# Double-buffering the first message pass beside the sort, and deepening the one-hot operand rings in the adjacency build

A Trainium2 kernel in raw Bass, reviewed for correctness before it was run.

## The reference

~~~python
import numpy as np
import jax
import jax.numpy as jnp
def _softmax(x, axis=-1):
    return jax.nn.softmax(x, axis=axis)
def _gelu(x):
    return jax.nn.gelu(x, approximate=True)
def _silu(x):
    return jax.nn.silu(x)
def _sigmoid(x):
    return jax.nn.sigmoid(x)
def _layernorm(x, axis=-1, eps=1e-05):
    m = jnp.mean(x, axis=axis, keepdims=True)
    v = jnp.var(x, axis=axis, keepdims=True)
    return (x - m) / jnp.sqrt(v + eps)
def _scatter_add(tgt, idx, src, axis=0):
    return tgt.at[idx].add(src)
def _segment_sum(src, seg, n):
    return jax.ops.segment_sum(src, seg, n)
kernel_name = 'mk_gnn_resnorm_d2_gnn_r8_d932fc'
def setup_inputs(seed: int=0):
    np.random.seed(seed)
    _w = jnp.asarray
    def _rec_inputs():
        import jax
        import jax.numpy as jnp
        _gk = jax.random.key(seed)
        x = -0.0003713 + 1 * jax.random.normal(jax.random.fold_in(_gk, 1), (12500, 128), jnp.float32)
        _s = jax.random.randint(jax.random.fold_in(_gk, 2), (100000,), 0, 12500, jnp.int32)
        _d = jax.random.randint(jax.random.fold_in(_gk, 3), (100000,), 0, 12500, jnp.int32)
        _loop = jnp.arange(12500, dtype=jnp.int32)
        src = jnp.concatenate([_s, _d, _loop])
        dst = jnp.concatenate([_d, _s, _loop])
        _o = jnp.argsort(dst, stable=True)
        src = src[_o]
        dst = dst[_o]
        edge_type_9 = jax.random.randint(jax.random.fold_in(_gk, 12), (212500,), 0, 9, jnp.int32)
        return (x, src, dst, edge_type_9)
    x, src, dst, edge_type_9 = _rec_inputs()
    def _L0_gnn_setup():
        import jax, jax.numpy as jnp
        import numpy as np
        N_NODES = 12500
        N_EDGES = 75000
        H = 128
        NUM_STEPS = 5
        key = jax.random.key(seed)
        ks = jax.random.split(key, 8)
        s = 0.05
        return {'x': jax.random.normal(ks[0], (N_NODES, H), dtype=jnp.float32), 'edge_index': jax.random.randint(ks[1], (2, N_EDGES), 0, N_NODES, dtype=jnp.int64), 'W_msg': jax.random.normal(ks[2], (H, H), dtype=jnp.float32) * s, 'b_msg': jax.random.normal(ks[3], (H,), dtype=jnp.float32) * s, 'W_ih': jax.random.normal(ks[4], (3 * H, H), dtype=jnp.float32) * s, 'W_hh': jax.random.normal(ks[5], (3 * H, H), dtype=jnp.float32) * s, 'b_ih': jax.random.normal(ks[6], (3 * H,), dtype=jnp.float32) * s, 'b_hh': jax.random.normal(ks[7], (3 * H,), dtype=jnp.float32) * s}
    _L0_gnn_all = _L0_gnn_setup()
    _L0_gnn_in = {k: v for k, v in _L0_gnn_all.items() if k in ('W_msg', 'b_msg', 'W_ih', 'W_hh', 'b_ih', 'b_hh')}
    del _L0_gnn_all
    def _L1_gnn_setup():
        import jax, jax.numpy as jnp
        import numpy as np
        NUM_EDGE_TYPES = 8
        HIDDEN = 128
        N_NODES = 6250
        N_EDGES = 75000
        def _gru_cell(x, h, W_ih, W_hh, b_ih, b_hh):
            H = h.shape[-1]
            gi = x @ W_ih.T + b_ih
            gh = h @ W_hh.T + b_hh
            i_r, i_z, i_n = (gi[:, :H], gi[:, H:2 * H], gi[:, 2 * H:])
            h_r, h_z, h_n = (gh[:, :H], gh[:, H:2 * H], gh[:, 2 * H:])
            r = jax.nn.sigmoid(i_r + h_r)
            z = jax.nn.sigmoid(i_z + h_z)
            n = jnp.tanh(i_n + r * h_n)
            return (1.0 - z) * n + z * h
        key = jax.random.key(seed)
        ks = jax.random.split(key, 10)
        H = HIDDEN
        h = jax.random.normal(ks[0], (N_NODES, H), dtype=jnp.float32)
        edge_index = jax.random.randint(ks[1], (2, N_EDGES), 0, N_NODES, dtype=jnp.int32)
        edge_type = jax.random.randint(ks[2], (N_EDGES,), 0, NUM_EDGE_TYPES + 1, dtype=jnp.int32)
        s = 1.0 / np.sqrt(H)
        W_msg = jax.random.uniform(ks[3], (H, H), jnp.float32, -s, s)
        b_msg = jax.random.uniform(ks[4], (H,), jnp.float32, -s, s)
        edge_embed = jax.random.normal(ks[5], (NUM_EDGE_TYPES + 1, H), dtype=jnp.float32)
        W_ih = jax.random.uniform(ks[6], (3 * H, H), jnp.float32, -s, s)
        W_hh = jax.random.uniform(ks[7], (3 * H, H), jnp.float32, -s, s)
        b_ih = jax.random.uniform(ks[8], (3 * H,), jnp.float32, -s, s)
        b_hh = jax.random.uniform(ks[9], (3 * H,), jnp.float32, -s, s)
        return {'h': h, 'edge_index': edge_index, 'edge_type': edge_type, 'num_nodes': N_NODES, 'W_msg': W_msg, 'b_msg': b_msg, 'edge_embed': edge_embed, 'W_ih': W_ih, 'W_hh': W_hh, 'b_ih': b_ih, 'b_hh': b_hh}
    _L1_gnn_all = _L1_gnn_setup()
    _L1_gnn_in = {k: v for k, v in _L1_gnn_all.items() if k in ('W_msg', 'b_msg', 'edge_embed', 'W_ih', 'W_hh', 'b_ih', 'b_hh')}
    del _L1_gnn_all
    return {'x': x, 'src': src, 'dst': dst, 'edge_type_9': edge_type_9, 'L0_gnn_W_msg': _L0_gnn_in['W_msg'], 'L0_gnn_b_msg': _L0_gnn_in['b_msg'], 'L0_gnn_W_ih': _L0_gnn_in['W_ih'], 'L0_gnn_W_hh': _L0_gnn_in['W_hh'], 'L0_gnn_b_ih': _L0_gnn_in['b_ih'], 'L0_gnn_b_hh': _L0_gnn_in['b_hh'], 'L1_gnn_W_msg': _L1_gnn_in['W_msg'], 'L1_gnn_b_msg': _L1_gnn_in['b_msg'], 'L1_gnn_edge_embed': _L1_gnn_in['edge_embed'], 'L1_gnn_W_ih': _L1_gnn_in['W_ih'], 'L1_gnn_W_hh': _L1_gnn_in['W_hh'], 'L1_gnn_b_ih': _L1_gnn_in['b_ih'], 'L1_gnn_b_hh': _L1_gnn_in['b_hh']}
def reference(x, src, dst, edge_type_9, L0_gnn_W_msg, L0_gnn_b_msg, L0_gnn_W_ih, L0_gnn_W_hh, L0_gnn_b_ih, L0_gnn_b_hh, L1_gnn_W_msg, L1_gnn_b_msg, L1_gnn_edge_embed, L1_gnn_W_ih, L1_gnn_W_hh, L1_gnn_b_ih, L1_gnn_b_hh):
    import jax
    import jax.numpy as jnp
    def _L0_gnn_ref(x, edge_index, W_msg, b_msg, W_ih, W_hh, b_ih, b_hh):
        import jax, jax.numpy as jnp
        import numpy as np
        N_NODES = 12500
        N_EDGES = 75000
        H = 128
        NUM_STEPS = 5
        num_nodes = x.shape[0]
        row, col = (edge_index[0], edge_index[1])
        def step(h, _):
            messages = h[col] @ W_msg.T + b_msg
            agg = jax.ops.segment_sum(messages, row, num_segments=num_nodes)
            gi = agg @ W_ih.T + b_ih
            gh = h @ W_hh.T + b_hh
            i_r, i_z, i_n = jnp.split(gi, 3, axis=-1)
            h_r, h_z, h_n = jnp.split(gh, 3, axis=-1)
            r = jax.nn.sigmoid(i_r + h_r)
            z = jax.nn.sigmoid(i_z + h_z)
            n = jnp.tanh(i_n + r * h_n)
            h_new = (1.0 - z) * n + z * h
            return (h_new, None)
        h, _ = jax.lax.scan(step, x, None, length=NUM_STEPS)
        return h
    def _L1_gnn_ref(h, edge_index, edge_type, num_nodes, W_msg, b_msg, edge_embed, W_ih, W_hh, b_ih, b_hh):
        import jax, jax.numpy as jnp
        import numpy as np
        NUM_EDGE_TYPES = 8
        HIDDEN = 128
        N_NODES = 6250
        N_EDGES = 75000
        def _gru_cell(x, h, W_ih, W_hh, b_ih, b_hh):
            H = h.shape[-1]
            gi = x @ W_ih.T + b_ih
            gh = h @ W_hh.T + b_hh
            i_r, i_z, i_n = (gi[:, :H], gi[:, H:2 * H], gi[:, 2 * H:])
            h_r, h_z, h_n = (gh[:, :H], gh[:, H:2 * H], gh[:, 2 * H:])
            r = jax.nn.sigmoid(i_r + h_r)
            z = jax.nn.sigmoid(i_z + h_z)
            n = jnp.tanh(i_n + r * h_n)
            return (1.0 - z) * n + z * h
        src = edge_index[0]
        dst = edge_index[1]
        src_h = h[src] @ W_msg.T + b_msg
        emb = edge_embed[jnp.clip(edge_type, 0, NUM_EDGE_TYPES)]
        msg = src_h + emb
        messages = jax.ops.segment_sum(msg, dst, num_segments=num_nodes)
        h_new = _gru_cell(messages, h[:num_nodes], W_ih, W_hh, b_ih, b_hh)
        result = jnp.zeros_like(h).at[:num_nodes].set(h_new)
        return result
    edge_index = jnp.stack([src, dst])
    x = _layernorm(x + _L0_gnn_ref(x, edge_index, L0_gnn_W_msg, L0_gnn_b_msg, L0_gnn_W_ih, L0_gnn_W_hh, L0_gnn_b_ih, L0_gnn_b_hh), axis=-1)
    x = _layernorm(x + _L1_gnn_ref(x, edge_index, edge_type_9, 12500, L1_gnn_W_msg, L1_gnn_b_msg, L1_gnn_edge_embed, L1_gnn_W_ih, L1_gnn_W_hh, L1_gnn_b_ih, L1_gnn_b_hh), axis=-1)
    return x
_drawn_inputs = setup_inputs
def setup_inputs(seed=0):
    import zlib
    import numpy as np
    out = dict(_drawn_inputs(seed))
    spreads = {}
    factors = {'L1_gnn_b_ih': 7.033, 'L1_gnn_b_hh': 8.0}
    for name, (base, spread) in spreads.items():
        noise = np.random.default_rng([zlib.crc32(name.encode()), seed]).standard_normal(out[name].shape)
        drawn = base * np.exp(spread * noise) if base else spread * noise
        out[name] = jnp.asarray(drawn.astype(out[name].dtype))
    for name, factor in factors.items():
        out[name] = (out[name] * factor).astype(out[name].dtype)
    return out
~~~

## The kernel before

This version passed the check below.

Parts that the change does not touch are left out, as marked.

~~~python
from contextlib import ExitStack
import concourse.bass as bass
from concourse import mybir
ALU = mybir.AluOpType
ACT = mybir.ActivationFunctionType
AX = mybir.AxisListType
F32 = mybir.dt.float32
F16 = mybir.dt.float16
F8 = mybir.dt.float8e4
I32 = mybir.dt.int32
U32 = mybir.dt.uint32
NODES = 12500
EDGES = 212500
H = 128
TYPES = 9
TC = 12
NT = 125
NTILES = NODES // NT
WT = 4
WN = NT * WT
WINDOWS = NODES // WN
EC = 125
CHUNKS = EDGES // EC
STEPS = 5
EPS = 1e-5
FAR = 1 << 20
def general_path(nc, x, src, dst, etype, W0, W1, b0, b1, bm0, bm1, emb, out):
    with ExitStack() as ctx:
        def sb(name, shape, dt=F32):
            return ctx.enter_context(nc.sbuf_tensor(name, shape, dt))
        def psum(name, shape, dt=F32):
            return ctx.enter_context(nc.psum_tensor(name, shape, dt))
        def sem(name):
            return ctx.enter_context(nc.semaphore(name))
        rows = nc.dram_tensor("state", [NODES, H], F32, kind="Internal").ap()
        sums = nc.dram_tensor("edge_sums", [NODES, H + TC], F32, kind="Internal").ap()
# ... lines 37 to 126 left out
        with nc.Block() as block:
# ... lines 128 to 131 left out
            def _(dve):
                dve.wait_ge(iota_ready, 1)
                dve.tensor_copy(iota_t[:, :], iota_i[0:EC, 0:TC]).then_inc(vc, 1)
                dve.wait_ge(vc, 8)
        def take(eng, sem, n=1):
# ... lines 137 to 143 left out
        def sum_edges(layer, in_sb, out_sb):
            with nc.Block() as block:
                @block.sync
                def _(sp):
                    by_tile = sums.rearrange("(a p) f -> a p f", p=NT)
                    with sp.Fori(0, NTILES // 4) as a:
                        for t in range(4):
                            sp.dma_start(by_tile[a * 4 + t], zeros[:, :]).then_inc(zeroed, 16)
                        take(sp, zeroed, 64)
                    sp.sem_inc(sums_clear, 1)
                @block.gpsimd
                def _(pool):
                    take(pool, sums_clear)
                    with pool.Fori(0, CHUNKS):
                        take(pool, idx_pool, 2)
                        pool.indirect_dma_start(msg_rows[:, :], None, rows,
                                                bass.IndirectOffsetOnAxis(ap=in_row[:, :], axis=0)).then_inc(msg_in, 16)
                        pool.indirect_dma_start(acc[:, :], None, sums,
                                                bass.IndirectOffsetOnAxis(ap=out_row[:, :], axis=0)).then_inc(acc_in, 16)
                        take(pool, acc_done, 2)
                        pool.indirect_dma_start(sums, bass.IndirectOffsetOnAxis(ap=write_row[:, :], axis=0),
                                                acc[:, :], None, bounds_check=NODES - 1, oob_is_err=False).then_inc(scattered, 16)
                        pool.wait_ge(scattered, 16)
                        pool.inc_swdge_sem([msg_in, acc_in, scattered], [16, 16, 16], mode="sub")
                        pool.sem_inc(idx_used, 1)
                @block.vector
                def _(dve):
                    dve.sem_inc(idx_used, 1)
                    with dve.Fori(0, CHUNKS) as c:
                        take(dve, idx_used)
                        dve.tensor_copy(out_f[:, :], out_sb[:, bass.ds(c, 1)]).then_inc(idx_pe, 1)
                        dve.tensor_copy(in_row[:, :], in_sb[:, bass.ds(c, 1)]).then_inc(idx_pool, 1)
                        dve.tensor_copy(out_row[:, :], out_sb[:, bass.ds(c, 1)]).then_inc(idx_pool, 1)
                        if layer:
                            dve.tensor_scalar(msg[:, H:H + TC], iota_t[:, :], typ_f[:, bass.ds(c, 1)], None, ALU.is_equal).then_inc(dve_own, 1)
                        else:
                            dve.tensor_scalar(msg[:, H:H + TC], iota_t[:, :], 0.0, None, ALU.is_equal).then_inc(dve_own, 1)
                        take(dve, bcast)
                        dve.tensor_scalar(same[:, :], banks[0][0:EC, 0:EC], out_f[:, :], None, ALU.is_equal).then_inc(dve_own, 1)
                        dve.wait_ge(dve_own, 2)
                        dve.tensor_tensor(scrap[:, :], same[:, :], lower[:, :], ALU.mult).then_inc(dve_own, 1)
# ... lines 185 to 194 left out
                        dve.wait_ge(acc_in, 16)
                        dve.tensor_tensor(acc[:, :], acc[:, :], banks[1][0:EC, 0:H + TC], ALU.add).then_inc(acc_done, 1)
                    take(dve, idx_used)
                @block.tensor
                def _(pe):
                    with pe.Fori(0, CHUNKS):
                        take(pe, idx_pe)
                        pe.transpose(banks[0][0:EC, 0:EC], out_f[:, 0:1].to_broadcast([EC, EC]), ident[0:EC, 0:EC]).then_inc(bcast, 1)
                        take(pe, same_ready)
                        pe.matmul(banks[1][0:EC, 0:H + TC], same[:, :], msg[:, :], start=True, stop=True).then_inc(sel_done, 1)
        (win_in, h_in, res_in, turned, s_done, agg_ps, agg_sb, gates_ps, rz_done, pre_n, n_done, new_done, back_ps,
         var_done, std_done, rows_done, stored) = (sem(n) for n in
# ... lines 207 to 210 left out
        def gru(L, residual, result):
            with nc.Block() as block:
# ... lines 213 to 223 left out
                def _(pe):
                    with pe.Fori(0, WINDOWS):
# ... lines 226 to 234 left out
                        pe.matmul(banks[2][:, 0:WN], w_sb[:, L, 0:H], sT[:, :], start=True, stop=False)
                        pe.matmul(banks[2][:, 0:WN], emb_sb[:, L, :], cT[:, :], start=False, stop=True).then_inc(agg_ps, 1)
                        take(pe, agg_sb)
                        for g in range(2):
                            pe.matmul(banks[3 + g][:, 0:WN], w_ih(L, g), agg[:, :], start=True, stop=False)
                            pe.matmul(banks[3 + g][:, 0:WN], w_hh(L, g), hT[:, :], start=False, stop=True)
                        pe.matmul(banks[5][:, 0:WN], w_ih(L, 2), agg[:, :], start=True, stop=True)
                        pe.matmul(banks[6][:, 0:WN], w_hh(L, 2), hT[:, :], start=True, stop=True).then_inc(gates_ps, 1)
                        take(pe, new_done)
                        for t in range(WT):
# ... lines 245 to 258 left out
                def _(dve):
                    with dve.Fori(0, WINDOWS):
                        take(dve, turned)
                        dve.tensor_copy(sT[:, :], banks[0][:, 0:WN])
                        dve.tensor_copy(hT[:, :], banks[7][:, 0:WN])
                        dve.tensor_copy(cT[:, :], banks[1][0:TC, 0:WN]).then_inc(s_done, 1)
                        take(dve, agg_ps)
                        dve.tensor_copy(agg[:, :], banks[2][:, 0:WN]).then_inc(agg_sb, 1)
# ... lines 267 to 285 left out
                        for t in range(WT):
                            last = dve.bn_stats(stats[:, t, :], res[:, t, :])
                        last.then_inc(dve_own, 1)
                        take(dve, dve_own)
                        for t in range(WT):
                            last = dve.bn_aggr(mv[:, t, :], stats[:, t, :])
                        last.then_inc(dve_own, 1)
                        take(dve, dve_own)
                        dve.tensor_scalar(var[:, :], mv[:, :, 1], EPS, None, ALU.add).then_inc(var_done, 1)
# ... lines 295 to 297 left out
                        for t in range(WT):
                            last = dve.tensor_scalar(new_rows[:, t, :], res[:, t, :], mv[:, t, 0:1], rstd[:, t:t + 1],
                                                     ALU.subtract, ALU.mult)
                        last.then_inc(rows_done, 1)
        with nc.Fori(0, STEPS - 1):
            sum_edges(0, dst_sb, src_sb)
# ... lines 304 to 308 left out
P = 128
COLS = 2048
KEYS = P * COLS
ROWS = KEYS // P
RUN = 16
BLOCKS = WINDOWS * NTILES
HALF = BLOCKS // 2
CODE_SHIFT, FROM_SHIFT, TO_SHIFT = 20, 13, 4
PAD_CODE = 2008
JOB_COLS = -(-BLOCKS // P)
EXTRA = JOB_COLS
JC = JOB_COLS + 1
WJ = NTILES + WT
TILE = 512
LOW = 2048.0
# ... lines 324 to 328 left out
def find_jobs(nc, f, src, dst, etype, xT):
    with ExitStack() as ctx:
        def sb(name, shape, dt=F32):
            return ctx.enter_context(nc.sbuf_tensor(name, shape, dt))
        def sem(name):
            return ctx.enter_context(nc.semaphore(name))
        banks = [ctx.enter_context(nc.psum_tensor(f"sort_bank{i}", [P, 512], F32)) for i in range(8)]
        bufs = [sb("keys_a", [P, COLS]), sb("keys_b", [P, COLS])]
        making = ExitStack()
        def made(name, dt=F32):
            return making.enter_context(nc.sbuf_tensor(name, [EC, CHUNKS], dt))
        lane = sb("lane", [P, 1], I32)
        bits = sb("bits", [P, 8], I32)
        sign = sb("sign", [P, 9])
        flip = sb("flip", [P, 8])
        x_win, ones_row, minus = sb("x_win", [H, WN]), sb("ones_row", [1, NT]), sb("minus_ident", [NT, NT], F16)
        msg_bank = banks[7]
        raw = [made(n, I32) for n in ("raw_from", "raw_to", "raw_kind")]
        fl = [made(f"fl{i}") for i in range(8)]
        integer, low = made("integer", I32), made("low", I32)
        keys_d = nc.dram_tensor("sorted_keys", [ROWS + 1, P], F32, kind="Internal").ap()
        firsts_d = nc.dram_tensor("first_keys", [ROWS], F32, kind="Internal").ap()
        edges_in, own, sign_ready = sem("edges_in"), sem("own"), sem("sign_ready")
        to_pe, on_psum, off_psum = sem("to_pe"), sem("on_psum"), sem("off_psum")
        x_in, x_used, first_made, first_high, first_rest, bank_free = (
            sem(n) for n in ("x_in", "x_used", "first_made", "first_high", "first_rest", "bank_free"))
        key_u = bufs[0][:, :].bitcast(U32)
        with nc.Block() as block:
            @block.sync
            def _(sp):
                for t, d in zip(raw, (dst, src, etype)):
                    sp.dma_start(t[:, :], d).then_inc(edges_in, 16)
                sp.wait_ge(edges_in, 48)
            @block.gpsimd
            def _(pool):
                pool.iota(lane[:, :], [[1, 1]], base=0, channel_multiplier=1).then_inc(sign_ready, 1)
                pool.memset(bufs[0][:, :].bitcast(I32), PAD_CODE << CODE_SHIFT).then_inc(sign_ready, 1)
                pool.wait_ge(sign_ready, 2)
                pool.memset(f.msgs0[96:P, :, :, :], 0.0)
            @block.vector
            def _(dve):
# ... lines 370 to 412 left out
        NAT = COLS.bit_length() - 1
        ALL = KEYS.bit_length() - 1
        BANK = 512
# ... lines 416 to 418 left out
        with nc.Block() as block:
# ... lines 420 to 467 left out
                        step(dve.tensor_tensor(o[:, :, 0, :], v[:, :, 0, :], v[:, :, 1, :], ALU.min),
                             dve.tensor_tensor(o[:, :, 1, :], v[:, :, 0, :], v[:, :, 1, :], ALU.max))
                        cur = 1 - cur
                sorted_in.append(cur)
            def sources():
                cur = (NAT - 1) * NAT // 2 % 2
                for k in range(NAT, ALL + 1):
                    cur = 1 - cur
                    if k > NAT:
                        yield cur
                        cur = 1 - cur
                        cur = (cur + k - NAT) % 2
                        yield cur
                        cur = 1 - cur
                    cur = (cur + NAT) % 2
            def of_window(half, w):
                return f.msgs0[0:NT, bass.ds(w * WT, WT), half, :]
            @block.sync
            def _(sp):
                sp.sem_inc(x_used, 1)
                with sp.Fori(0, WINDOWS) as w:
                    take(sp, x_used)
                    sp.dma_start(x_win[:, :], xT[:, bass.ds(w * WN, WN)]).then_inc(x_in, 16)
                take(sp, x_used)
            @block.tensor
            def _(pe):
                with pe.Fori(0, WINDOWS) as w:
                    take(pe, x_in, 16)
                    take(pe, bank_free)
                    for t in range(WT):
                        out = msg_bank[0:NT, t * H:(t + 1) * H]
                        pe.matmul(out, x_win[:, t * NT:(t + 1) * NT], f.w[:, 0, 0:H], start=t == 0, stop=False, skip_group_check=True)
                        ins = pe.matmul(out, ones_row[:, :], f.b_msg[0:1, 0, :], start=False, stop=True, skip_group_check=True)
                    ins.then_inc(first_made, 1)
                    take(pe, first_high)
                    pe.sem_inc(x_used, 1)
                    pe.matmul(msg_bank[0:NT, :], minus[:, :], of_window(0, w), start=False, stop=True,
                              skip_group_check=True).then_inc(first_rest, 1)
                take(pe, bank_free)
                for turn, cur in enumerate(sources()):
                    for b in range(4):
                        pe.wait_ge(to_pe, turn * 4 + b + 1)
                        for i in range(4 * b, 4 * b + 4):
                            ins = pe.transpose(banks[b][:, (i % 4) * P:(i % 4 + 1) * P], bufs[cur][:, i * P:(i + 1) * P], f.ident[:, :])
                        ins.then_inc(on_psum, 1)
            @block.scalar
            def _(act):
                act.sem_inc(bank_free, 1)
                by_tile = msg_bank[0:NT, :].rearrange("p (t f) -> p t f", t=WT)
                with act.Fori(0, WINDOWS) as w:
                    take(act, first_made)
                    act.copy(of_window(0, w), by_tile).then_inc(first_high, 1)
                    take(act, first_rest)
                    act.activation(of_window(1, w), by_tile, ACT.Copy, scale=LOW).then_inc(bank_free, 1)
                for turn, cur in enumerate(sources()):
                    for b in range(4):
                        act.wait_ge(on_psum, turn * 4 + b + 1)
                        act.copy(bufs[1 - cur][:, b * BANK:(b + 1) * BANK], banks[b][:, :]).then_inc(off_psum, 1)
        f.keys, f.spare = bufs[sorted_in[0]], bufs[1 - sorted_in[0]]
        f.keys_d, f.firsts_d = keys_d, firsts_d
        cut_jobs(nc, f, sem, sb, banks)
def block_code(dve, step, number, neg, tmp, out):
    step(dve.tensor_scalar(neg, number, float(HALF), None, ALU.is_lt))
    step(dve.tensor_scalar(tmp, number, -1.0, float(HALF - 1), ALU.mult, ALU.add))
    step(dve.tensor_scalar(number, number, -float(HALF), None, ALU.add))
    step(dve.tensor_tensor(out, number, tmp, ALU.max))
    step(dve.scalar_tensor_tensor(out=out, in0=neg, scalar=2048.0, in1=out, op0=ALU.mult, op1=ALU.add))
    step(dve.tensor_scalar(out, out, 8.0, None, ALU.add))
def cut_jobs(nc, f, sem, sb, banks):
# ... lines 537 to 560 left out
    with nc.Block() as block:
        @block.sync
        def _(sp):
# ... lines 564 to 567 left out
            sp.wait_ge(stored, 48)
            sp.dma_start(firsts[:, :], f.firsts_d.rearrange("(a b) -> a b", a=1).to_broadcast([P, ROWS])).then_inc(firsts_in, 16)
            flat = f.keys_d.rearrange("a b -> (a b)")
            sp.dma_start(shifted[:, :], flat[RUN:RUN + KEYS].rearrange("(p c) -> p c", p=P)).then_inc(shifted_in, 16)
            sp.wait_ge(shifted_in, 16)
        @block.gpsimd
        def _(pool):
# ... lines 575 to 580 left out
            def gather(out, index, sem_in):
                pool.indirect_dma_start(out, None, f.keys_d, bass.IndirectOffsetOnAxis(ap=index, axis=0)).then_inc(sem_in, 16)
            for c in range(JC):
                gather(row_a[:, c, :], rows_i[:, 0, c:c + 1], rows_in)
# ... lines 585 to 659 left out
        def _(pe):
            m = 0
            for i in range(3):
                pe.wait_ge(fields, i + 1)
                for c0 in range(0, JC, 4):
# ... lines 665 to 669 left out
                    m += 1
            pe.matmul(banks[7][0:1, 0:2], f.ones[:, 0:1], sums[:, :], start=True, stop=True).then_inc(total, 1)
        @block.scalar
        def _(act):
            m = 0
            for i, out in enumerate((f.job_from, f.job_to, f.job_kind)):
                for c0 in range(0, JC, 4):
                    width = (min(c0 + 4, JC) - c0) * P
                    act.wait_ge(turned, m + 1)
                    act.activation(out[:, c0 * P:c0 * P + width], banks[m % 7][:, 0:width], ACT.Copy,
                                   bias=-1.0 if i == 0 else 0.0).then_inc(moved, 1)
                    m += 1
                    if m % -(-JC // 4) == 0:
                        act.wait_ge(moved, m)
                        act.sem_inc(field_used, 1)
GROUP = WT
GROUPS = NTILES // GROUP
LOAD = 10
LOADS = NTILES // LOAD
SLOTS = 5
BATCH = 8
WORDS = TILE // 4
def windows_of(a):
    return a.rearrange("(w t p) f -> w p t f", t=WT, p=NT)
def network(nc, f, x, xT, out):
    with ExitStack() as ctx:
        def sb(name, shape, dt=F32):
            return ctx.enter_context(nc.sbuf_tensor(name, shape, dt))
        def sem(name):
            return ctx.enter_context(nc.semaphore("net_" + name))
        banks = [ctx.enter_context(nc.psum_tensor(f"net_bank{i}", [P, TILE], F32)) for i in range(4)]
        pair = [ctx.enter_context(nc.psum_tensor(f"net_pair{i}", [P, 2, TILE], F32)) for i in range(2)]
        halves = [[p[:, i, :] for i in range(2)] for p in pair]
        sums_ps, gates_ps = (banks[0:2], halves[0]), banks[2:4] + halves[1]
        msg_ps, turn_ps = gates_ps[0], gates_ps[1]
        msgs = [f.msgs0, sb("messages1", [P, NTILES, 2, H], F16)]
        h, agg, high = sb("h_win", [H, WN]), sb("agg_win", [H, WN]), sb("high_win", [H, WN])
# ... lines 707 to 719 left out
        state_d = nc.dram_tensor("state_T", [H, NODES], F32, kind="Internal").ap()
        rows_d = nc.dram_tensor("normed_rows", [NODES, H], F32, kind="Internal").ap()
        def window(a, w):
            return a[:, bass.ds(w * WN, WN)]
        def pe_messages(pe, Lm, of):
            for t in range(WT):
                ins = pe.matmul(msg_ps[0:NT, t * H:(t + 1) * H], of[:, t * NT:(t + 1) * NT], f.w[:, Lm, 0:H], start=True, stop=True)
            ins.then_inc(msg_done, 1)
        def by_tile(ps):
            return ps[0:NT, :].rearrange("p (t f) -> p t f", t=WT)
        def dve_messages(dve, Lm, to, w):
            take(dve, msg_done)
            dve.drain()
            dve.tensor_tensor(msg[:, :, :], by_tile(msg_ps), f.b_msg[0:NT, Lm, :].unsqueeze(1).to_broadcast([NT, WT, H]), ALU.add).then_inc(msg_ready, 1)
            take(dve, high_ready)
            dve.tensor_tensor(rest[:, :, :], msg[:, :, :], to[0:NT, bass.ds(w * WT, WT), 0, :], ALU.subtract).then_inc(rest_ready, 1)
        def act_messages(act, to, w, then=None):
            take(act, msg_ready)
            act.copy(to[0:NT, bass.ds(w * WT, WT), 0, :], msg[:, :, :]).then_inc(high_ready, 1)
            if then:
                then()
# ... lines 741 to 791 left out
        def dve_residual(dve, bank):
            take(dve, back_done)
            take(dve, res_in, 16)
            dve.tensor_tensor(msg[:, :, :], res[:, :, :], by_tile(bank), ALU.add).then_inc(own, 1)
        def dve_stats(dve):
            take(dve, own)
            for t in range(WT):
                last = dve.bn_stats(stats[:, t, :], msg[:, t, :])
            last.then_inc(own, 1)
        def dve_variance(dve):
            take(dve, own)
            for t in range(WT):
                last = dve.bn_aggr(mv[:, t, :], stats[:, t, :])
            last.then_inc(own, 1)
            take(dve, own)
            dve.tensor_scalar(var[:, :], mv[:, :, 1], EPS, None, ALU.add).then_inc(var_ready, 1)
# ... lines 808 to 811 left out
        def dve_normed(dve):
# ... lines 813 to 815 left out
            for t in range(WT):
                last = dve.tensor_scalar(rows[:, t, :], msg[:, t, :], mv[:, t, 0:1], rstd[:, t:t + 1], ALU.subtract, ALU.mult)
            last.then_inc(rows_ready, 1)
        def act_norm(act):
            take(act, var_ready)
            act.activation(std[:, :], var[:, :], ACT.Sqrt).then_inc(std_ready, 1)
        def act_sums(act, parity):
            take(act, sums_done)
            act.copy(high[:, :], sums_ps[parity][0][:, 0:WN]).then_inc(high_out, 1)
        def dve_sums(dve, parity):
            take(dve, high_out)
            dve.scalar_tensor_tensor(out=agg[:, :], in0=sums_ps[parity][1][:, 0:WN], scalar=1.0 / LOW, in1=high[:, :],
                                     op0=ALU.mult, op1=ALU.add).then_inc(agg_ready, 1)
        def advance(now, after_it, norm):
            Lm = 1 if norm else 0
            with nc.Block() as block:
# ... lines 832 to 880 left out
                def _(act):
                    def load_state(w):
                        act.dma_start(h[:, :], window(state_d, w)).then_inc(h_in, 16)
                        if norm:
                            act.dma_start(res[:, :, :], windows_of(x)[w]).then_inc(res_in, 16)
                    def post(w, last=False):
                        def move():
                            act.dma_start(window(state_d, w), new[:, :]).then_inc(state_out, 16)
# ... lines 889 to 919 left out
                    with dve.Fori(0, WINDOWS // 2) as pair:
                        post(pair * 2)
                        dve_sums(dve, 1)
                        post(pair * 2 + 1)
                        dve_sums(dve, 0)
                    post(WINDOWS - 1)
        def build_and_advance():
            with ExitStack() as building:
                def sb(name, shape, dt=F32):
                    return building.enter_context(nc.sbuf_tensor(name, shape, dt))
                col_i = sb("col_i", [P, TILE], I32)
                col = sb("col", [P, TILE], F16)
                col_b = sb("col_b", [P, P, BATCH], F16)
                from_w = sb("from_w", [P, WJ], F16)
                to_f, kind_f = sb("to_f", [P, WJ]), sb("kind_f", [P, WJ])
                hot_from = [sb(f"hot_from{i}", [P, P, BATCH], F16) for i in range(3)]
                hot_to = [sb(f"hot_to{i}", [P, TILE], F16) for i in range(BATCH)]
                strip = [sb(f"strip{i}", [P, GROUP * WORDS], U32) for i in range(SLOTS)]
                group_msgs = [sb(f"group_msgs{i}", [P, GROUP, 2, H], F16) for i in range(SLOTS)]
                (iota_in, b_own, hot_ready, hot_free, pair_ready, strip_ready, strip_free, strip_seen, summed, rz_done,
                 rz_taken, n_done) = (sem(n) for n in (
                    "iota_in", "b_own", "hot_ready", "hot_free", "pair_ready", "strip_ready", "strip_free", "strip_seen", "summed",
                    "rz_done", "rz_taken", "n_done"))
                pair_free = [sem("pair_free0"), sem("pair_free1")]
                strip_out, group_in = ([sem(f"{n}{i}") for i in range(SLOTS)] for n in ("strip_out", "group_in"))
                jobs = [(i, c) for i in range(WT) for c in (i, WT + i)] + [(i, WT + i) for i in range(WT, NTILES)]
                firsts = [n for n, (slot, _) in enumerate(jobs) if slot % 2 == 0 and (n == 0 or jobs[n - 1][0] != slot)]
                PAIRS_BEHIND = 3
                def says(u):
                    last = (firsts + [WJ])[u + 1] - 1 - BATCH
                    if last < 0:
                        return last // 2 + 1
                    return max(v for v in range(len(firsts)) if firsts[v] <= last) + 1
                def used_before(u):
                    return says(u) - (says(u - 1) if u else -PAIRS_BEHIND - 1)
                batches = WJ // BATCH
                ring = [b % 2 for b in range(batches - 1)] + [2]
                BEHIND = 2
                PE_RZ, PE_N, PE_MSG = 1, 5, 12
                ACT_RZ, ACT_N, ACT_MSG = 2, 7, 13
                DVE_RZ, DVE_N, DVE_NEW, DVE_MSG = 4, 7, 9, 15
                with nc.Block() as block:
                    @block.gpsimd
                    def _(pool):
                        pool.iota(col_i[:, :], [[1, TILE]], base=0, channel_multiplier=0).then_inc(iota_in, 1)
                    @block.vector
                    def _(dve):
                        def window_jobs(w, post):
                            dve.drain()
                            for out, jobs_of in ((from_w, f.job_from), (kind_f, f.job_kind), (to_f, f.job_to)):
                                dve.tensor_copy(out[:, 0:WT], jobs_of[:, bass.ds(w * WT + EXTRA * P, WT)])
                                last = dve.tensor_copy(out[:, WT:WJ], jobs_of[:, bass.ds(w * NTILES, NTILES)])
                            last.then_inc(b_own, 1)
                            take(dve, b_own)
                            for n, (slot, c) in enumerate(jobs):
                                b, i = divmod(n, BATCH)
                                if i == 0:
                                    cols = slice(b * BATCH, (b + 1) * BATCH)
                                    dve.tensor_tensor(hot_from[ring[b]][:, :, :], col_b[:, :, :],
                                                      from_w[:, cols].unsqueeze(1).to_broadcast([P, P, BATCH]), ALU.is_equal)
                                if n in firsts and used_before(firsts.index(n)):
                                    take(dve, hot_free, used_before(firsts.index(n)))
                                dve.tensor_scalar(hot_to[i][:, WN:TILE], col[:, 0:TC], kind_f[:, c:c + 1], None, ALU.is_equal)
                                dve.tensor_scalar(hot_to[i][:, 0:WN], col[:, 0:WN], to_f[:, c:c + 1], None, ALU.is_equal).then_inc(hot_ready, 1)
                                if slot % GROUP == GROUP - 1 and (n == WJ - 1 or jobs[n + 1][0] != slot) and post:
                                    after(slot // GROUP, w - 1)
                        def after(g, w):
                            if g == 0:
                                dve_sums(dve, 0)
                            if g == DVE_RZ:
                                take(dve, rz_ready)
                                dve.sem_inc(rz_taken, 1)
                            if g == DVE_N:
                                take(dve, n_done)
                                dve_candidate(dve, 0, *gates_ps[0:2])
                            if g == DVE_NEW:
                                dve_new(dve)
                            if g == DVE_MSG:
                                dve_messages(dve, 0, msgs[1], w)
                                take(dve, state_out, 16)
                        take(dve, iota_in)
                        dve.tensor_copy(col[:, :], col_i[:, :])
                        dve.tensor_copy(col_b[:, :, :], col_i[:, 0:P].unsqueeze(2).to_broadcast([P, P, BATCH])).then_inc(b_own, 1)
                        take(dve, b_own)
                        dve.sem_inc(hot_free, PAIRS_BEHIND)
# ... lines 1005 to 1009 left out
                            after(g, WINDOWS - 1)
                    @block.tensor
                    def _(pe):
                        def tiles(g):
                            for n, (slot, c) in enumerate(jobs):
                                if slot // GROUP != g:
                                    continue
                                b, i = divmod(c, BATCH)
                                half = slot // 2 % 2
                                out = pair[half][:, slot % 2, :]
                                start = n == 0 or jobs[n - 1][0] != slot
                                stop = n == WJ - 1 or jobs[n + 1][0] != slot
                                if start and slot % 2 == 0:
                                    take(pe, pair_free[half])
                                take(pe, hot_ready)
                                ins = pe.matmul(out, hot_from[ring[b]][:, :, i], hot_to[n % BATCH][:, :], start=start, stop=stop)
                                if n in firsts:
                                    ins.then_inc(hot_free, 1)
                                if stop and slot % 2 == 1:
                                    ins.then_inc(pair_ready, 1)
                        def sums(g):
                            take(pe, strip_seen)
                            take(pe, group_in[g % SLOTS], 16)
                            for i in range(GROUP):
                                counts = strip[g % SLOTS][0:NT, i * WORDS:(i + 1) * WORDS].bitcast(F8)[:, 0:WN]
                                for half, ps in enumerate(sums_ps[0]):
                                    ins = pe.matmul(ps[:, 0:WN], group_msgs[g % SLOTS][0:NT, i, half, :], counts,
                                                    start=g == 0 and i == 0, stop=g == GROUPS - 1 and i == GROUP - 1)
                            ins.then_inc(*((summed, 1) if g < GROUPS - 1 else (sums_done, 1)))
                        def after(g):
                            if g == 0:
# ... lines 1041 to 1065 left out
                    def _(act):
                        def load_state(w):
                            act.dma_start(h[:, :], window(xT, w)).then_inc(h_in, 16)
                        def after(g, w, last=False):
                            def move():
                                act.dma_start(window(state_d, w), new[:, :]).then_inc(state_out, 16)
# ... lines 1072 to 1082 left out
                        def window_strips(w):
                            for g in range(GROUPS):
                                take(act, strip_free)
                                for half in range(2):
                                    take(act, pair_ready)
                                    words = strip[g % SLOTS][:, 2 * half * WORDS:2 * (half + 1) * WORDS]
                                    act.activation(words.bitcast(F8), pair[half][:, :, :].rearrange("p a b -> p (a b)"), ACT.Copy,
                                                   saturate=False).then_inc(strip_ready if half else pair_free[0], 1)
                                if w is not None:
                                    after(g, w)
# ... lines 1093 to 1103 left out
                    def _(sp):
                        sp.sem_inc(pair_free[1], 1)
                        with sp.Fori(0, WINDOWS) as w:
# ... lines 1107 to 1110 left out
                            for g in range(GROUPS):
                                at = (w + g) % GROUPS * (GROUP * WORDS)
                                sp.dma_start(group_msgs[g % SLOTS][:, :, :, :], msgs[0][:, bass.ds((w + g) % GROUPS * GROUP, GROUP), :, :]).then_inc(group_in[g % SLOTS], 16)
                                take(sp, strip_ready)
                                sp.sem_inc(pair_free[1], 1)
                                sp.sem_inc(strip_seen, 1)
                                sp.dma_start(f.tiles_d[w][:, bass.ds(at, GROUP * WORDS)], strip[g % SLOTS][:, :]).then_inc(strip_out[g % SLOTS], 16)
                                if g >= SLOTS - 2:
                                    sent(g - SLOTS + 2)
# ... lines 1120 to 1127 left out
        with ExitStack() as ring:
            loads = [ring.enter_context(nc.sbuf_tensor(f"load{i}", [P, LOAD * WORDS], U32)) for i in range(SLOTS)]
# ... lines 1130 to 1134 left out
        PART = WINDOWS // SLOTS
        KINDS_TURN, EMBED, GATES, BACK, STORE = 6, 12, 18, 52, 84
# ... lines 1137 to 1148 left out
        L = 1
        with nc.Block() as block:
            @block.sync
            def _(sp):
                by_node = f.tiles_d.rearrange("w p c -> p w c")
                with sp.Fori(0, WINDOWS) as v:
                    for i in range(SLOTS):
                        take(sp, load_free[i])
                        sp.dma_start(strips[i].rearrange("p w g c -> p w (g c)"),
                                     by_node[:, i * PART:(i + 1) * PART, bass.ds(v * GROUP * WORDS, GROUP * WORDS)]).then_inc(load_in[i], 16)
                for free in load_free:
                    take(sp, free)
            @block.tensor
            def _(pe):
# ... lines 1163 to 1176 left out
                def after(k):
# ... lines 1178 to 1182 left out
                    if k == EMBED:
                        take(pe, kindT_ready)
                        pe.matmul(gates_ps[1][:, 0:WN], f.emb[:, :], kindT[:, :], start=True, stop=True).then_inc(embed_done, 1)
                    if k == GATES:
                        take(pe, agg_full)
# ... lines 1188 to 1213 left out
            def _(act):
                def load_state(v):
                    act.dma_start(h[:, :], window(state_d, v)).then_inc(h_in, 16)
                    act.dma_start(res[:, :, :], windows_of(rows_d)[v]).then_inc(res_in, 16)
                def after(k, v, last=False):
                    if k == GATES + 4:
                        take(act, gates_done)
# ... lines 1221 to 1233 left out
                def tiles(v=None):
                    for k in range(0, NTILES, 2):
                        take(act, tile_done[0])
                        act.copy(turned[k % 4][:, :], turn[0][0:NT, 0:WN]).then_inc(tile_out[0], 1)
                        if v is not None:
                            after(k, v)
# ... lines 1240 to 1305 left out
def gnn_kernel(nc, x, xT, src, dst, etype, W0, W1, b0, b1, bm0, bm1, emb, out):
    with ExitStack() as ctx:
        f = Fast()
        def sb(name, shape, dt=F32):
            return ctx.enter_context(nc.sbuf_tensor(name, shape, dt))
        def sem(name):
            return ctx.enter_context(nc.semaphore(name))
        f.ident, f.zeros, f.ones = sb("f_ident", [P, P]), sb("f_zeros", [1, P]), sb("f_ones", [P, 1])
        f.general = sb("general", [1, 1], I32)
        f.tiles_d = nc.dram_tensor("adjacency", [WINDOWS, P, NTILES * WORDS], U32, kind="Internal").ap()
# ... lines 1316 to 1352 left out
def kernel(x, src, dst, edge_type_9, L0_gnn_W_msg, L0_gnn_b_msg, L0_gnn_W_ih, L0_gnn_W_hh, L0_gnn_b_ih, L0_gnn_b_hh,
# ... lines 1354 to 1378 left out
    args = [nc.dram_tensor(k, a.shape, mybir.dt.from_np(a.dtype), kind="ExternalInput").ap() for k, a in arrays.items()]
    out = nc.dram_tensor("out_0", (NODES, H), mybir.dt.float32, kind="ExternalOutput").ap()
# ... lines 1381 to 1384 left out
~~~

## The change

The first-layer message loop in `find_jobs` gets two `x_win` buffers and two PSUM banks, with one semaphore per buffer. The next window's load and matmuls can then overlap the scalar engine's drain of the current window. The 25 windows are unrolled by five so that buffer parity is static. In `build_and_advance`, `hot_to` grows from 8 to 13 buffers and `hot_from` from 3 to 4. The vector engine can then run further ahead of the tensor engine, with the credit count derived from the ring length.

~~~diff
--- before.py
+++ after.py
@@ -340,19 +340,20 @@
         lane = sb("lane", [P, 1], I32)
         bits = sb("bits", [P, 8], I32)
         sign = sb("sign", [P, 9])
         flip = sb("flip", [P, 8])
-        x_win, ones_row, minus = sb("x_win", [H, WN]), sb("ones_row", [1, NT]), sb("minus_ident", [NT, NT], F16)
-        msg_bank = banks[7]
+        x_win = [sb(f"x_win{i}", [H, WN]) for i in range(2)]
+        ones_row, minus = sb("ones_row", [1, NT]), sb("minus_ident", [NT, NT], F16)
+        msg_bank = banks[6:8]
         raw = [made(n, I32) for n in ("raw_from", "raw_to", "raw_kind")]
         fl = [made(f"fl{i}") for i in range(8)]
         integer, low = made("integer", I32), made("low", I32)
         keys_d = nc.dram_tensor("sorted_keys", [ROWS + 1, P], F32, kind="Internal").ap()
         firsts_d = nc.dram_tensor("first_keys", [ROWS], F32, kind="Internal").ap()
         edges_in, own, sign_ready = sem("edges_in"), sem("own"), sem("sign_ready")
         to_pe, on_psum, off_psum = sem("to_pe"), sem("on_psum"), sem("off_psum")
-        x_in, x_used, first_made, first_high, first_rest, bank_free = (
-            sem(n) for n in ("x_in", "x_used", "first_made", "first_high", "first_rest", "bank_free"))
+        first_made, first_high, first_rest = sem("first_made"), sem("first_high"), sem("first_rest")
+        x_in, x_used, bank_free = ([sem(f"{n}{i}") for i in range(2)] for n in ("x_in", "x_used", "bank_free"))
         key_u = bufs[0][:, :].bitcast(U32)
         with nc.Block() as block:
             @block.sync
             def _(sp):
@@ -479,47 +480,55 @@
                         cur = (cur + k - NAT) % 2
                         yield cur
                         cur = 1 - cur
                     cur = (cur + NAT) % 2
+            UNROLL = 5
             def of_window(half, w):
                 return f.msgs0[0:NT, bass.ds(w * WT, WT), half, :]
             @block.sync
             def _(sp):
-                sp.sem_inc(x_used, 1)
-                with sp.Fori(0, WINDOWS) as w:
-                    take(sp, x_used)
-                    sp.dma_start(x_win[:, :], xT[:, bass.ds(w * WN, WN)]).then_inc(x_in, 16)
-                take(sp, x_used)
+                for used in x_used:
+                    sp.sem_inc(used, 1)
+                with sp.Fori(0, WINDOWS // UNROLL) as r:
+                    for i in range(UNROLL):
+                        take(sp, x_used[i % 2])
+                        sp.dma_start(x_win[i % 2][:, :], xT[:, bass.ds(r * (UNROLL * WN) + i * WN, WN)]).then_inc(x_in[i % 2], 16)
+                for used in x_used:
+                    take(sp, used)
             @block.tensor
             def _(pe):
-                with pe.Fori(0, WINDOWS) as w:
-                    take(pe, x_in, 16)
-                    take(pe, bank_free)
-                    for t in range(WT):
-                        out = msg_bank[0:NT, t * H:(t + 1) * H]
-                        pe.matmul(out, x_win[:, t * NT:(t + 1) * NT], f.w[:, 0, 0:H], start=t == 0, stop=False, skip_group_check=True)
-                        ins = pe.matmul(out, ones_row[:, :], f.b_msg[0:1, 0, :], start=False, stop=True, skip_group_check=True)
-                    ins.then_inc(first_made, 1)
-                    take(pe, first_high)
-                    pe.sem_inc(x_used, 1)
-                    pe.matmul(msg_bank[0:NT, :], minus[:, :], of_window(0, w), start=False, stop=True,
-                              skip_group_check=True).then_inc(first_rest, 1)
-                take(pe, bank_free)
+                with pe.Fori(0, WINDOWS // UNROLL) as r:
+                    for i in range(UNROLL):
+                        take(pe, x_in[i % 2], 16)
+                        take(pe, bank_free[i % 2])
+                        for t in range(WT):
+                            out = msg_bank[i % 2][0:NT, t * H:(t + 1) * H]
+                            pe.matmul(out, x_win[i % 2][:, t * NT:(t + 1) * NT], f.w[:, 0, 0:H], start=t == 0, stop=False, skip_group_check=True)
+                            ins = pe.matmul(out, ones_row[:, :], f.b_msg[0:1, 0, :], start=False, stop=True, skip_group_check=True)
+                        ins.then_inc(first_made, 1)
+                        take(pe, first_high)
+                        pe.sem_inc(x_used[i % 2], 1)
+                        pe.matmul(msg_bank[i % 2][0:NT, :], minus[:, :], of_window(0, r * UNROLL + i), start=False, stop=True,
+                                  skip_group_check=True).then_inc(first_rest, 1)
+                for free in bank_free:
+                    take(pe, free)
                 for turn, cur in enumerate(sources()):
                     for b in range(4):
                         pe.wait_ge(to_pe, turn * 4 + b + 1)
                         for i in range(4 * b, 4 * b + 4):
                             ins = pe.transpose(banks[b][:, (i % 4) * P:(i % 4 + 1) * P], bufs[cur][:, i * P:(i + 1) * P], f.ident[:, :])
                         ins.then_inc(on_psum, 1)
             @block.scalar
             def _(act):
-                act.sem_inc(bank_free, 1)
-                by_tile = msg_bank[0:NT, :].rearrange("p (t f) -> p t f", t=WT)
-                with act.Fori(0, WINDOWS) as w:
-                    take(act, first_made)
-                    act.copy(of_window(0, w), by_tile).then_inc(first_high, 1)
-                    take(act, first_rest)
-                    act.activation(of_window(1, w), by_tile, ACT.Copy, scale=LOW).then_inc(bank_free, 1)
+                for free in bank_free:
+                    act.sem_inc(free, 1)
+                with act.Fori(0, WINDOWS // UNROLL) as r:
+                    for i in range(UNROLL):
+                        by_tile = msg_bank[i % 2][0:NT, :].rearrange("p (t f) -> p t f", t=WT)
+                        take(act, first_made)
+                        act.copy(of_window(0, r * UNROLL + i), by_tile).then_inc(first_high, 1)
+                        take(act, first_rest)
+                        act.activation(of_window(1, r * UNROLL + i), by_tile, ACT.Copy, scale=LOW).then_inc(bank_free[i % 2], 1)
                 for turn, cur in enumerate(sources()):
                     for b in range(4):
                         act.wait_ge(on_psum, turn * 4 + b + 1)
                         act.copy(bufs[1 - cur][:, b * BANK:(b + 1) * BANK], banks[b][:, :]).then_inc(off_psum, 1)
@@ -687,8 +696,9 @@
 LOAD = 10
 LOADS = NTILES // LOAD
 SLOTS = 5
 BATCH = 8
+RING = 13
 WORDS = TILE // 4
 def windows_of(a):
     return a.rearrange("(w t p) f -> w p t f", t=WT, p=NT)
 def network(nc, f, x, xT, out):
@@ -931,10 +941,10 @@
                 col = sb("col", [P, TILE], F16)
                 col_b = sb("col_b", [P, P, BATCH], F16)
                 from_w = sb("from_w", [P, WJ], F16)
                 to_f, kind_f = sb("to_f", [P, WJ]), sb("kind_f", [P, WJ])
-                hot_from = [sb(f"hot_from{i}", [P, P, BATCH], F16) for i in range(3)]
-                hot_to = [sb(f"hot_to{i}", [P, TILE], F16) for i in range(BATCH)]
+                hot_from = [sb(f"hot_from{i}", [P, P, BATCH], F16) for i in range(4)]
+                hot_to = [sb(f"hot_to{i}", [P, TILE], F16) for i in range(RING)]
                 strip = [sb(f"strip{i}", [P, GROUP * WORDS], U32) for i in range(SLOTS)]
                 group_msgs = [sb(f"group_msgs{i}", [P, GROUP, 2, H], F16) for i in range(SLOTS)]
                 (iota_in, b_own, hot_ready, hot_free, pair_ready, strip_ready, strip_free, strip_seen, summed, rz_done,
                  rz_taken, n_done) = (sem(n) for n in (
@@ -943,18 +953,18 @@
                 pair_free = [sem("pair_free0"), sem("pair_free1")]
                 strip_out, group_in = ([sem(f"{n}{i}") for i in range(SLOTS)] for n in ("strip_out", "group_in"))
                 jobs = [(i, c) for i in range(WT) for c in (i, WT + i)] + [(i, WT + i) for i in range(WT, NTILES)]
                 firsts = [n for n, (slot, _) in enumerate(jobs) if slot % 2 == 0 and (n == 0 or jobs[n - 1][0] != slot)]
-                PAIRS_BEHIND = 3
                 def says(u):
-                    last = (firsts + [WJ])[u + 1] - 1 - BATCH
+                    last = (firsts + [WJ])[u + 1] - 1 - RING
                     if last < 0:
                         return last // 2 + 1
                     return max(v for v in range(len(firsts)) if firsts[v] <= last) + 1
                 def used_before(u):
                     return says(u) - (says(u - 1) if u else -PAIRS_BEHIND - 1)
+                PAIRS_BEHIND = len(firsts) - 1 - says(len(firsts) - 1)
                 batches = WJ // BATCH
-                ring = [b % 2 for b in range(batches - 1)] + [2]
+                ring = [b % 3 for b in range(batches - 1)] + [3]
                 BEHIND = 2
                 PE_RZ, PE_N, PE_MSG = 1, 5, 12
                 ACT_RZ, ACT_N, ACT_MSG = 2, 7, 13
                 DVE_RZ, DVE_N, DVE_NEW, DVE_MSG = 4, 7, 9, 15
@@ -978,10 +988,10 @@
                                     dve.tensor_tensor(hot_from[ring[b]][:, :, :], col_b[:, :, :],
                                                       from_w[:, cols].unsqueeze(1).to_broadcast([P, P, BATCH]), ALU.is_equal)
                                 if n in firsts and used_before(firsts.index(n)):
                                     take(dve, hot_free, used_before(firsts.index(n)))
-                                dve.tensor_scalar(hot_to[i][:, WN:TILE], col[:, 0:TC], kind_f[:, c:c + 1], None, ALU.is_equal)
-                                dve.tensor_scalar(hot_to[i][:, 0:WN], col[:, 0:WN], to_f[:, c:c + 1], None, ALU.is_equal).then_inc(hot_ready, 1)
+                                dve.tensor_scalar(hot_to[n % RING][:, WN:TILE], col[:, 0:TC], kind_f[:, c:c + 1], None, ALU.is_equal)
+                                dve.tensor_scalar(hot_to[n % RING][:, 0:WN], col[:, 0:WN], to_f[:, c:c + 1], None, ALU.is_equal).then_inc(hot_ready, 1)
                                 if slot % GROUP == GROUP - 1 and (n == WJ - 1 or jobs[n + 1][0] != slot) and post:
                                     after(slot // GROUP, w - 1)
                         def after(g, w):
                             if g == 0:
@@ -1021,9 +1031,9 @@
                                 stop = n == WJ - 1 or jobs[n + 1][0] != slot
                                 if start and slot % 2 == 0:
                                     take(pe, pair_free[half])
                                 take(pe, hot_ready)
-                                ins = pe.matmul(out, hot_from[ring[b]][:, :, i], hot_to[n % BATCH][:, :], start=start, stop=stop)
+                                ins = pe.matmul(out, hot_from[ring[b]][:, :, i], hot_to[n % RING][:, :], start=start, stop=stop)
                                 if n in firsts:
                                     ins.then_inc(hot_free, 1)
                                 if stop and slot % 2 == 1:
                                     ins.then_inc(pair_ready, 1)
~~~

## The check

The check is the build for the chip, then a run in the instruction-level simulator with its race detector on. The run must end, and the outputs must be finite and agree with the reference within bounds. The ways it can end:

A. it passes
B. a data race: two accesses to the same memory (SBUF, PSUM or DRAM) that nothing orders, a PSUM bank conflict among them
C. a semaphore race: a wait that different increments can meet, or an increment or clear that is not ordered with a wait and can change what the wait sees
D. deadlock or hang: instructions wait on each other for ever, whether the build finds the cycle, the simulator stops, or the run times out
E. NaN or inf turns up in an output or on the way
F. wrong values: finite, but they differ from the reference by more than the check allows
G. a read of memory that was never written or still holds another tile's data, or an access out of bounds
H. the build refuses the kernel: no space, an operand or instruction that the hardware rules do not allow, or a check of the builder such as low-precision accumulation
I. the chip stops the program with an error

## The review, before the run

**`hot_to` ring (riskiest).** `WJ` = 104 = 8·13, so `n % RING` continues cleanly across windows. `firsts` is [0, 4, 8, 10, …, 102], 50 entries. `says(49)` has `last` = 104−1−13 = 90, so v = 43 and the result is 44. `PAIRS_BEHIND` is therefore 50−1−44 = 5.

Takes in one window telescope to 44+5+1 = 50, equal to the tensor engine's 50 `hot_free` increments. Net of the five starting credits, unit u waits for `says(u)+1` real increments, so `firsts[says(u)]` is finished:
- u=0 (n 0..3) overwrites up to n=94 of the previous window. `says` = −4, so n=96 is done.
- u=1 overwrites up to 98. `says` = −2, so 100 is done.
- u=2 overwrites up to 100, and 102 is done.
- u=3 overwrites up to 102, and n=0 of this window is done.
- u=4 writes n=12,13 over 103 and 0, and n=4 is done.
- u=6 overwrites up to 4, and 8 is done. u=8 overwrites up to 8, and 10 is done.

`says` never decreases, so no take is negative. Every wait is looser than with the ring of 8, so the change adds no deadlock. `used_before` reads `PAIRS_BEHIND` only when called, after its assignment.

**`hot_from` ring.** Batch b is written at n=8b, before that unit's own take, so only the preceding take protects it. That take has `last` = 8b−14, so 8b−12 is finished. The batch overwritten is b−3, last read at 8b−17. Safe.

At the wrap, b=0 replaces batch 9 (n ≤ 79) with 92 finished. b=1 replaces batch 10 (≤ 87) with 100 finished. b=2 replaces batch 11, with the current window's n=4 already finished. Batch 12 has slot 3 to itself. Writer and reader both index `ring[b]`, and the first eight permuted jobs all lie in batch 0.

**Message loop counts.** `i % 2` runs 0,1,0,1,0 in each of five trips, identically on all three engines. Buffer 0 gets 15 uses and buffer 1 gets 10. `x_used` and `bank_free` each see 1+15 and 1+10 increments, against 15+1 and 10+1 takes. Slot 0 repeats at the trip boundary, where its own semaphore simply serialises it.

**`x_win` reuse.** `pe.sem_inc(x_used[i % 2], 1)` follows `take(pe, first_high)`, which follows `first_made` on the last matmul. Only one DMA per `x_in` semaphore is ever in flight.

**Shared `first_made`, `first_high`, `first_rest`.** The tensor engine waits for `first_high` within every window, and the scalar engine consumes `first_rest` before the next `first_made`. None of them can hold two windows' counts, and each increment is ordered after the previous decrement.

**PSUM.** Banks 6 and 7 are disjoint from the sort's banks 0..3. The Trainium skill's PSUM page says a starting matmul clears bits only in its own bank, so alternating banks leaves the other accumulation intact. The `minus` matmul accumulates into the same bank as its window, and `bank_free[i % 2]` holds back the next write. Both banks are taken before the sort, and `cut_jobs` reuses them in a later Block.

**Indices.** `r * UNROLL + i` reaches 24, so `xT` ends at 12500 and the message tiles at 100. Similar expressions (`pair * 2 + 1`) already occur. Numerics are unchanged.

**Space (least trusted).** `find_jobs` gains 2000 bytes per partition. The build gains 2048 + 5·1024 = 7168, making its own tensors about 48 KB beside 102 KB of messages. The other window buffers and weights come to roughly 34 KB. The three job tables add 16 KB if fp16 or 32 KB if fp32. The Trainium skill's SBUF page gives about 208 KiB usable. fp16 tables fit; fp32 tables would come very close or exceed it. Their declarations are not shown. The copies into fp32 `to_f` and `kind_f` suggest fp16 sources.

A 0.87, B 0.03, C 0.01, D 0.02, E 0.005, F 0.01, G 0.005, H 0.045, I 0.005.

Forecast: A.

## The result

The version passed the check.

## Which parts matter

Each of these was run through the same check:

- the change without its part at lines 982 to 1025 (from `dve.tensor_scalar(hot_to[i][:, WN:TILE], col[:, 0:TC], kind_f[:, c:c +`) of the kernel before: failed with a data race ("RaceCondition: Single-core race (core 0) / WRITE(hot_to0) without proper synchronization with prior op READ(hot_to0) which is PE instruction #514, but this WRITE is only synchronized with PE instructions through #513. / Prior Instruction I-3881 :  PE Matmult out=[dt.float32@net_pair0_set:[[1024, 128], [1, 512]]] in=[dt.float16@hot_to0_set:[[512, 128], [1, 512]], dt.float16@hot_from0_set:[[1024, 128], [8, 128]]] start_tensor_calc=True stop_tensor_calc=False tile_size=(128, 128) tile_position=(0, 0)  update:S[net_hot_free]++1")

## Why

**What the run with a part left out decides.** It put `hot_to[i]` and `hot_to[n % BATCH]` back, so writer and reader used eight buffers while the credits were still computed for `RING` = 13. It failed with `WRITE(hot_to0) without proper synchronization with prior op READ(hot_to0)`.

The named matmul starts but does not stop its sum, reads `hot_from0` and `hot_to0`, and updates `net_hot_free`. With eight buffers that fits only job n=0. The next write of that buffer is at n=8, unit u=2, where `says(2)` = (−4)//2 + 1 = −1. Net of starting credits, the wait asks for `says(u)+1` = 0 increments of the current window, so nothing covers the read at n=0. The credits should therefore be computed for no more buffers than the indices use.

**The credit sum.** In the passing version, the takes up to and including each unit's own require `firsts[says(u)]` to have finished (units 5 and 7 take nothing themselves), and that job lies past the last one overwritten. `PAIRS_BEHIND` is 50−1−44 = 5, and for the old ring of 8 the same formula gives the old constant, 3. Takes in one window sum to 44+5+1 = 50, matching 50 increments on `if n in firsts`.

Leaving the constant at 3 would take 48 against 50. The vector engine would gain two credits per window and could in time overwrite a buffer still being read (not run).

**The wrap.** `WJ` is 104 = 8·13, so `n % RING` runs on unbroken from one window to the next. A depth of 12 would leave 104 % 12 = 8, and the next window's n=0 would reuse a buffer last read eight jobs earlier, not twelve (not run).

**`hot_from`.** A batch is written at n=8b, before its own take. The preceding take covers jobs up to 8b−12. With `ring = [b % 3 ...]` the replaced batch was last read at 8b−17. The old alternation of two would replace a batch read until 8b−9, past what is known finished. By this count the fourth buffer is needed with the longer `hot_to` ring (not run). Across the wrap, batches 0, 1 and 2 replace batches 9, 10 and 11, all finished by then. Batch 12 keeps buffer 3.

**The message loop.** Buffer 0 is used 15 times and buffer 1 ten times. Each `x_used` and `bank_free` gets its one starting increment plus those, and the same number of takes, the last after the loop. `pe.sem_inc(x_used[i % 2], 1)` stands after `take(pe, first_high)`. The `first_high` increment comes from a copy which itself waited on `first_made`, so the reads of `x_win` are over.

The per-buffer `x_in` matters. One shared semaphore could be filled partly by the other buffer's load (not run). The three semaphores still shared are safe because the tensor engine waits for `first_high` in each window before going on, and the scalar engine takes `first_rest` before it signals the next `first_high`.

**Not settled.** No run leaves out the message-loop part or the `hot_from` part alone, so the need for the per-buffer semaphores and for the fourth `hot_from` buffer rests on the counts. Whether the change saves time is not shown. The pass shows that the buffers fit, but not with how much room.

## On a chip

One `hot_free` increment per slot pair vouches for every earlier matmul only because matmuls finish in issue order, and ScalarE may read one message bank while TensorE fills the other; the Trainium skill's TensorE and PSUM pages state both for trn2, different banks being reported clean there. What stays open is whether the deeper buffers gain any time on the chip, since no timing is shown.

## The review in hindsight

The forecast of A was right. The deciding step was computing `PAIRS_BEHIND` as 5 and then listing, unit by unit, which job each write replaces and which job is known finished. The left-out run failed at exactly that coupling: with credits for 13 and only eight buffers used, the write at n=8 has no wait that covers n=0.

The review was also right to judge `hot_from` by the take before the batch rather than the batch's own. It could have gone one step further: the same numbers show that the old two-way alternation would not have been enough.

It gave space the least trust, with estimated table sizes because the declarations were not in view. The build's success closed that doubt; the estimate itself could not.

## What to carry to other kernels

When a ring of buffers is deepened, change the writer's index, the reader's index and the credit count together; the run above raced when the credits stood for 13 and the indices for 8. Check that the ring length divides the jobs per trip, or count the wrap by hand. Then recount every other buffer guarded by the same semaphore, because looser credits let its writer run ahead too.
